# A change to a kernel

A Trainium2 kernel in raw Bass. Each change is traced through the code before it is run; then its result is given, and at the end why.

## The inputs

From the reference program:

~~~python
kernel_name = 'mk_cond_resid_d1_seqx_r2_4d1124'
_drawn_inputs = setup_inputs
def setup_inputs(seed: int=0):
    np.random.seed(seed)
    _w = jnp.asarray
    def _rec_inputs():
        import jax
        import jax.numpy as jnp
        _rk = jax.random.key(seed)
        x = 8.748e-05 + 1 * jax.random.normal(jax.random.fold_in(_rk, 1), (8, 512, 1024), jnp.float32)
        _lenS = 512 - jax.random.randint(jax.random.fold_in(_rk, 7), (8,), 0, max(1, 512 // 4) + 1, jnp.int32)
        _lenS2 = 512 - jax.random.randint(jax.random.fold_in(_rk, 8), (8,), 0, max(1, 512 // 4) + 1, jnp.int32)
        cond_2048 = -9.80646e-05 + 1.00041 * jax.random.normal(jax.random.fold_in(_rk, 11), (8, 1024), jnp.float32)
        return (x, cond_2048)
    x, cond_2048 = _rec_inputs()
    def _L0_cond_setup():
        import jax, jax.numpy as jnp
        import numpy as np
        DT = 0.01
        EPSILON = 0.08
        ALPHA = 0.7
        BETA = 0.8
        CLAMP = 20.0
        B, T, N = (128, 128, 1024)
        def _derivative(q, p, drive, coupling, bias):
            i_couple = jnp.tanh(q) @ coupling.T
            dq = q - q ** 3 / 3.0 - p + drive + i_couple + bias
            dp = EPSILON * (q + ALPHA - BETA * p)
            return (dq, dp)
        def _rk4_step(q, p, drive, coupling, bias):
            dq1, dp1 = _derivative(q, p, drive, coupling, bias)
            dq2, dp2 = _derivative(q + 0.5 * DT * dq1, p + 0.5 * DT * dp1, drive, coupling, bias)
            dq3, dp3 = _derivative(q + 0.5 * DT * dq2, p + 0.5 * DT * dp2, drive, coupling, bias)
            dq4, dp4 = _derivative(q + DT * dq3, p + DT * dp3, drive, coupling, bias)
            q_next = q + DT / 6.0 * (dq1 + 2 * dq2 + 2 * dq3 + dq4)
            p_next = p + DT / 6.0 * (dp1 + 2 * dp2 + 2 * dp3 + dp4)
            q_next = jnp.clip(q_next, -CLAMP, CLAMP)
            p_next = jnp.clip(p_next, -CLAMP, CLAMP)
            return (q_next, p_next)
        key = jax.random.key(seed)
        k1, k2, k3, k4 = jax.random.split(key, 4)
        return {'q0': jax.random.normal(k1, (B, N), dtype=jnp.float32), 'p0': jax.random.normal(k2, (B, N), dtype=jnp.float32), 'input_drive_seq': jax.random.normal(k3, (B, T, N), dtype=jnp.float32), 'coupling': jax.random.normal(k4, (N, N), dtype=jnp.float32) * 0.01, 'bias': jnp.zeros((N,), dtype=jnp.float32)}
    _L0_cond_all = _L0_cond_setup()
    _L0_cond_in = {k: v for k, v in _L0_cond_all.items() if k in ('coupling', 'bias')}
    del _L0_cond_all
    return {'x': x, 'cond_2048': cond_2048, 'L0_cond_coupling': _L0_cond_in['coupling'], 'L0_cond_bias': _L0_cond_in['bias']}
def setup_inputs(seed=0):
    import zlib
    import numpy as np
    out = dict(_drawn_inputs(seed))
    spreads = {'L0_cond_bias': (0.0, 0.1)}
    factors = {}
    for name, (base, spread) in spreads.items():
        noise = np.random.default_rng([zlib.crc32(name.encode()), seed]).standard_normal(out[name].shape)
        drawn = base * np.exp(spread * noise) if base else spread * noise
        out[name] = jnp.asarray(drawn.astype(out[name].dtype))
    for name, factor in factors.items():
        out[name] = (out[name] * factor).astype(out[name].dtype)
    return out
~~~

## The kernel

This version passes the check below.

~~~python
from contextlib import ExitStack
import concourse.bass as bass
from concourse import mybir
F32 = mybir.dt.float32
BF16 = mybir.dt.bfloat16
ALU = mybir.AluOpType
ACT = mybir.ActivationFunctionType
AX_X = mybir.AxisListType.X
DT = 0.01
EPSILON = 0.08
ALPHA = 0.7
BETA = 0.8
CLAMP = 20.0
P = 128
PARTS = 3
STAGES = 4
AHEAD = [0.5 * DT, 0.5 * DT, DT, DT / 6.0]
def build(nc: bass.Bass, x, cond, coupling, bias, out):
    B, T, N = x.shape
    CH = N // P
    GROUPS = [(0, 3), (3, 5), (5, CH)]
    G = len(GROUPS)
    LANES = 32
    W = CH * B
    STEPS = P // B
    BLOCKS = T // STEPS
    HALF = 512
    assert P % B == 0 and T % STEPS == 0 and N % HALF == 0 and N == 2 * HALF
    x_rows = x.rearrange("b (k t) n -> k t b n", t=STEPS)
    out_rows = out.rearrange("b (k t) n -> k t b n", t=STEPS)
    def rows(tile):
        return tile[:, :]
    ctx = ExitStack()
    with ctx:
        def sbuf(name, shape, dtype=F32):
            return ctx.enter_context(nc.sbuf_tensor(name, shape, dtype))
        def psum(name, cols=HALF):
            return ctx.enter_context(nc.psum_tensor(name, [P, cols], F32))
        def sem(name):
            return ctx.enter_context(nc.semaphore(name))
        identity = sbuf("identity", [P, P])
        ones = sbuf("ones", [P, P])
        coupling_rows = sbuf("coupling_rows", [P, CH, N])
        cond_rows = sbuf("cond_rows", [B, N])
        bias_rows = sbuf("bias_rows", [CH, P])
        bias_col = sbuf("bias_col", [P, CH])
        whole = [sbuf(f"whole{i}", [P, HALF]) for i in range(2)]
        left = [sbuf(f"left{i}", [P, HALF]) for i in range(2)]
        weights = [sbuf(f"weights{k}", [P, CH, N], BF16) for k in range(PARTS)]
        act_words = sbuf("act_words", [P, CH, PARTS, B])
        act_parts = act_words[:, :, :, :].rearrange("p c k b -> p (c k b)").bitcast(BF16)
        Q = [sbuf(f"Q{s}", [P, CH, B]) for s in range(STAGES)]
        R = [sbuf(f"R{s}", [P, CH, B]) for s in range(STAGES)]
        drive_less_p = [sbuf(f"drive_less_p{s}", [P, CH, B]) for s in range(STAGES)]
        ahead = [sbuf(f"ahead{s}", [P, CH, B]) for s in range(STAGES)]
        current = [sbuf(f"current{s}", [P, CH, B]) for s in range(STAGES)]
        square = [sbuf(f"square{s}", [P, CH, B]) for s in range(STAGES)]
        third = [sbuf(f"third{s}", [P, CH, B]) for s in range(STAGES)]
        cubic = [sbuf(f"cubic{s}", [P, CH, B]) for s in range(STAGES)]
        known = [sbuf(f"known{s}", [P, CH, B]) for s in range(STAGES)]
        base = [sbuf(f"base{s}", [P, CH, B]) for s in range(STAGES)]
        unclipped = sbuf("unclipped", [P, CH, B])
        v_turned = sbuf("v_turned", [P, CH, LANES])
        v_current = sbuf("v_current", [P, CH, B])
        dp_part = [sbuf(f"dp_part{s}", [P, CH, B]) for s in range(STAGES)]
        dp = [sbuf(f"dp{s}", [P, CH, B]) for s in range(STAGES)]
        dp_mid = sbuf("dp_mid", [P, CH, B])
        dp_twice = sbuf("dp_twice", [P, CH, B])
        dp_most = sbuf("dp_most", [P, CH, B])
        dp_all = sbuf("dp_all", [P, CH, B])
        p_step = [sbuf(f"p_step{s}", [P, CH, B]) for s in range(STAGES)]
        p_unclipped = sbuf("p_unclipped", [P, CH, B])
        dq_part = [sbuf(f"dq_part{s}", [P, CH, B]) for s in range(STAGES - 1)]
        dq = [sbuf(f"dq{s}", [P, CH, B]) for s in range(STAGES - 1)]
        dq_mid = sbuf("dq_mid", [P, CH, B])
        dq_three = sbuf("dq_three", [P, CH, B])
        dq_most = sbuf("dq_most", [P, CH, B])
        x_in = [sbuf(f"x_in{i}", [P, N]) for i in range(2)]
        x_out = [sbuf(f"x_out{i}", [P, N]) for i in range(2)]
        drive = [sbuf(f"drive{i}", [P, STEPS, CH, B]) for i in range(2)]
        trace = [sbuf(f"trace{i}", [P, CH, STEPS, B]) for i in range(2)]
        u_psum = [psum(f"u{g}") for g in range(G)]
        v_psum = psum("v", CH * LANES)
        in_psum = [psum("in_low"), psum("in_high")]
        out_psum = [psum("out_low"), psum("out_high")]
        ones_made, identity_made = sem("ones_made"), sem("identity_made")
        coupling_loaded, small_loaded = sem("coupling_loaded"), sem("small_loaded")
        turned, turned_copied = sem("turned"), sem("turned_copied")
        left_made, weights_made = sem("left_made"), sem("weights_made")
        start_turned, bias_ready, v_cleared = sem("start_turned"), sem("bias_ready"), sem("v_cleared")
        x_loaded = [sem(f"x_loaded{i}") for i in range(2)]
        x_again = [sem(f"x_again{i}") for i in range(2)]
        stored = [sem(f"stored{i}") for i in range(2)]
        drive_turned, drive_ready = sem("drive_turned"), sem("drive_ready")
        trace_done, trace_turned, out_added = sem("trace_done"), sem("trace_turned"), sem("out_added")
        u_ready, u_taken = sem("u_ready"), sem("u_taken")
        v_ready, v_turned_ready, v_current_ready = sem("v_ready"), sem("v_turned_ready"), sem("v_current_ready")
        q_ready, q_unclipped = sem("q_ready"), sem("q_unclipped")
        tanh_ready, rest_ready, parts_ready = sem("tanh_ready"), sem("rest_ready"), sem("parts_ready")
        square_ready, third_ready, cubic_ready = sem("square_ready"), sem("third_ready"), sem("cubic_ready")
        known_ready = sem("known_ready")
        ahead_ready, base_ready = sem("ahead_ready"), sem("base_ready")
        drive_less_p_ready, p_ready = sem("drive_less_p_ready"), sem("p_ready")
        dp_part_ready, dp_ready, p_step_ready = sem("dp_part_ready"), sem("dp_ready"), sem("p_step_ready")
        dp_mid_ready, dp_twice_ready, dp_most_ready = sem("dp_mid_ready"), sem("dp_twice_ready"), sem("dp_most_ready")
        dp_all_ready, p_unclipped_ready = sem("dp_all_ready"), sem("p_unclipped_ready")
        dq_part_ready, dq_ready, dq_mid_ready = sem("dq_part_ready"), sem("dq_ready"), sem("dq_mid_ready")
        dq_three_ready, dq_most_ready = sem("dq_three_ready"), sem("dq_most_ready")
        block = ctx.enter_context(nc.Block())
        def for_blocks(eng, run):
            run(0, 0, True, False)
            run(1, 1, True, False)
            with eng.Fori(1, BLOCKS // 2 - 1) as pair:
                run(pair * 2, 0, True, True, pair)
                run(pair * 2 + 1, 1, True, True, pair)
            run(BLOCKS - 2, 0, True, True)
            run(BLOCKS - 1, 1, False, True)
        def counts(eng, b, t, s):
            n = (b * STEPS + t) * STAGES + s
            values = [eng.snap(n * G + i) for i in range(1, 2 * G + 1)]
            return values[:G], values[G:]
        def upper(words):
            return words.bitcast(BF16)[:, 1::2]
        @block.sync
        def _(eng):
            for c in range(CH):
                eng.dma_start(coupling_rows[:, c, :], coupling[c * P:(c + 1) * P, :]).then_inc(coupling_loaded, 16)
            eng.dma_start(cond_rows[:, :], cond).then_inc(small_loaded, 16)
            eng.dma_start(bias_rows[:, :], bias.rearrange("(c p) -> c p", p=P)).then_inc(small_loaded, 16)
            for k in range(2):
                eng.dma_start(rows(x_in[k]), x_rows[k]).then_inc(x_loaded[k], 16)
            def store(b, slot):
                eng.wait_ge(out_added, b * 2 + 3)
                eng.dma_start(out_rows[b], rows(x_out[slot])).then_inc(stored[slot], 16)
            def run(b, slot, has_next, has_done, pair=None):
                if pair is None:
                    pair = b // 2
                if has_done:
                    store(b - 2, slot)
                    eng.wait_ge(stored[slot], pair * 16)
                eng.dma_start(rows(x_out[slot]), x_rows[b]).then_inc(x_again[slot], 16)
                if not (isinstance(b, int) and b >= BLOCKS - 2):
                    eng.wait_ge(drive_turned, b + 1)
                    eng.dma_start(rows(x_in[slot]), x_rows[b + 2]).then_inc(x_loaded[slot], 16)
            for_blocks(eng, run)
            for slot in range(2):
                store(BLOCKS - 2 + slot, slot)
            for slot in range(2):
                eng.wait_ge(stored[slot], 16 * (BLOCKS // 2))
        @block.tensor
        def _(eng):
            def turn_drive(b, slot, pair):
                eng.wait_ge(x_loaded[slot], pair * 16 + 16)
                if not (isinstance(b, int) and b == 0):
                    eng.wait_ge(drive_ready, b * CH)
                for c in range(CH):
                    mm = eng.transpose(in_psum[c * P // HALF][:, c * P % HALF:c * P % HALF + P],
                                       x_in[slot][:, c * P:(c + 1) * P], identity[:, :])
                mm.then_inc(drive_turned, 1)
            def turn_trace(b, slot):
                eng.wait_ge(trace_done, (b + 1) * STEPS)
                eng.wait_ge(out_added, b * 2 + 1)
                for c in range(CH):
                    mm = eng.transpose(out_psum[c * P // HALF][:, c * P % HALF:c * P % HALF + P],
                                       trace[slot][:, c, :, :].rearrange("p t b -> p (t b)"), identity[:, :])
                mm.then_inc(trace_turned, 1)
            def products_by_targets(targets, sources):
                (a, z), bank = GROUPS[targets], u_psum[targets]
                for m in range(a, z):
                    at = (m - a) * PARTS * B
                    for g in sources:
                        for k in range(*GROUPS[g]):
                            for w in range(PARTS):
                                mm = eng.matmul(bank[:, at:at + PARTS * B],
                                                weights[w][:, k, m * P:(m + 1) * P], parts(k),
                                                start=(m, g, k, w) == (a, 1, GROUPS[1][0], 0),
                                                stop=False, skip_group_check=True)
                return mm
            def products_by_lanes(g):
                a, z = GROUPS[g]
                for k in range(a, z):
                    for w in range(PARTS):
                        targets = weights[w][:, k, :].rearrange("p (c j i) -> p c j i", j=P // LANES, i=LANES)
                        for j in range(P // LANES):
                            mm = eng.matmul(v_psum[j * LANES:j * LANES + PARTS * B, :], parts(k),
                                            targets[:, :, j, :], start=(k, w) == (a, 0),
                                            stop=(k, w) == (z - 1, PARTS - 1), tile_position=(0, j * LANES))
                return mm
            def parts(k):
                return act_parts[:, k * 2 * PARTS * B + 1:(k + 1) * 2 * PARTS * B:2]
            eng.wait_ge(identity_made, 1)
            eng.wait_ge(coupling_loaded, 16 * CH)
            for n in range(2 * CH):
                k, h = n // 2, n % 2
                if n >= 2:
                    eng.wait_ge(turned_copied, n - 1)
                for m in range(HALF // P):
                    mm = eng.transpose(in_psum[h][:, m * P:(m + 1) * P],
                                       coupling_rows[:, h * HALF // P + m, k * P:(k + 1) * P], identity[:, :])
                mm.then_inc(turned, 1)
            eng.wait_ge(small_loaded, 32)
            for c in range(CH):
                eng.transpose(out_psum[0][:, c * B:(c + 1) * B], cond_rows[:, c * P:(c + 1) * P],
                              identity[0:B, 0:B])
            eng.transpose(out_psum[1][:, 0:CH], bias_rows[:, :], identity[0:CH, 0:CH]).then_inc(start_turned, 1)
            eng.wait_ge(turned_copied, 2 * CH)
            turn_drive(0, 0, 0)
            eng.wait_ge(weights_made, 2 * CH * PARTS)
            eng.wait_ge(v_cleared, 1)
            def run(b, slot, has_next, has_done, pair=None):
                if pair is None:
                    pair = b // 2
                if has_next:
                    turn_drive(b + 1, 1 - slot, pair + slot)
                if has_done:
                    turn_trace(b - 2, slot)
                with eng.Fori(0, STEPS * STAGES) as s:
                    n = b * (STEPS * STAGES) + s
                    c = [eng.snap(n * G + i) for i in range(1, G + 1)]
                    eng.wait_ge(parts_ready, c[0])
                    products_by_lanes(0).then_inc(v_ready, G)
                    for g in range(1, G):
                        eng.wait_ge(parts_ready, c[g])
                        mm = products_by_targets(0, [g])
                    mm.then_inc(u_ready, 1)
                    products_by_targets(2, [1])
                    products_by_targets(1, [1, 2]).then_inc(u_ready, 1)
                    products_by_targets(2, [2]).then_inc(u_ready, 1)
            for_blocks(eng, run)
            for slot in range(2):
                turn_trace(BLOCKS - 2 + slot, slot)
        @block.scalar
        def _(eng):
            def take_drive(b, slot):
                eng.wait_ge(drive_turned, b + 1)
                for c in range(CH):
                    eng.activation(drive[slot][:, :, c, :],
                                   in_psum[c * P // HALF][:, c * P % HALF:c * P % HALF + P]
                                   .rearrange("p (t b) -> p t b", b=B),
                                   ACT.Identity, bias=bias_col[:, c:c + 1]).then_inc(drive_ready, 1)
            def tanh(g, q):
                a, z = GROUPS[g]
                eng.activation(act_words[:, a:z, 0, :], q[:, a:z, :], ACT.Tanh).then_inc(tanh_ready, 1)
            for n in range(2 * CH):
                eng.wait_ge(turned, n + 1)
                if n >= 2:
                    eng.wait_ge(weights_made, PARTS * (n - 1))
                eng.copy(whole[n % 2][:, :], in_psum[n % 2][:, :]).then_inc(turned_copied, 1)
            eng.wait_ge(q_ready, G)
            for g in range(G):
                tanh(g, Q[0])
            eng.wait_ge(bias_ready, 1)
            take_drive(0, 0)
            def run(b, slot, has_next, has_done, pair=None):
                if has_next:
                    take_drive(b + 1, 1 - slot)
                with eng.Fori(0, STEPS) as t:
                    for s in range(STAGES):
                        now, then = counts(eng, b, t, s)
                        eng.wait_ge(q_ready, now[-1])
                        eng.activation(square[s][:, :, :], Q[s][:, :, :], ACT.Square).then_inc(square_ready, G)
                        for g in range(G):
                            eng.wait_ge(q_ready, then[g])
                            tanh(g, Q[(s + 1) % STAGES])
                    eng.copy(trace[slot][:, :, bass.ds(t, 1), :].rearrange("p c o b -> p (c o) b"),
                             Q[0][:, :, :]).then_inc(trace_done, 1)
            for_blocks(eng, run)
        @block.gpsimd
        def _(eng):
            eng.memset(ones[:, :], 1.0).then_inc(ones_made, 1)
            eng.wait_ge(ones_made, 1)
            eng.affine_select(identity[:, :], ones[:, :], [[-1, P]], ALU.is_equal, 0.0, base=0,
                              channel_multiplier=1).then_inc(identity_made, 1)
            eng.wait_ge(q_ready, G)
            eng.tensor_copy(R[0][:, :, :], Q[0][:, :, :]).then_inc(p_ready, G)
            def run(b, slot, has_next, has_done, pair=None):
                with eng.Fori(0, STEPS) as t:
                    drive_now = drive[slot][:, bass.ds(t, 1), :, :].rearrange("p o c b -> p (o c) b")
                    def less_p(s, count):
                        eng.wait_ge(p_ready, count)
                        eng.tensor_tensor(drive_less_p[s][:, :, :], drive_now, R[s][:, :, :],
                                          ALU.subtract).then_inc(drive_less_p_ready, G)
                    for s in range(STAGES):
                        if s > 0:
                            before = now[-1]
                        now, then = counts(eng, b, t, s)
                        if s == 0:
                            eng.wait_ge(drive_ready, b * CH + CH)
                            less_p(0, now[-1])
                        else:
                            eng.wait_ge(u_taken, before)
                            eng.wait_ge(dq_part_ready, now[-1])
                            eng.tensor_tensor(dq[s - 1][:, :, :], dq_part[s - 1][:, :, :],
                                              current[s - 1][:, :, :], ALU.add)\
                               .then_inc(dq_ready, 2 * G if s == 1 else G)
                        if s == 3:
                            eng.wait_ge(dq_ready, now[-1])
                            eng.tensor_tensor(dq_mid[:, :, :], dq[1][:, :, :], dq[2][:, :, :],
                                              ALU.add).then_inc(dq_mid_ready, STAGES * G)
                            eng.wait_ge(dp_twice_ready, now[-1])
                            eng.tensor_tensor(dp_most[:, :, :], dp_twice[:, :, :], dp[0][:, :, :],
                                              ALU.add).then_inc(dp_most_ready, STAGES * G)
                        eng.wait_ge(p_ready, now[-1])
                        eng.tensor_scalar(dp_part[s][:, :, :], R[s][:, :, :], -BETA, ALPHA,
                                          ALU.mult, ALU.add).then_inc(dp_part_ready, G)
                        eng.wait_ge(dp_part_ready, now[-1])
                        eng.wait_ge(q_ready, now[-1])
                        eng.tensor_tensor(dp[s][:, :, :], dp_part[s][:, :, :], Q[s][:, :, :],
                                          ALU.add).then_inc(dp_ready, G)
                        eng.wait_ge(dp_ready, now[-1])
                        if s < 3:
                            eng.tensor_scalar(p_step[s][:, :, :], dp[s][:, :, :], EPSILON * AHEAD[s], None,
                                              ALU.mult).then_inc(p_step_ready, G)
                            eng.wait_ge(p_step_ready, now[-1])
                            eng.tensor_tensor(R[s + 1][:, :, :], p_step[s][:, :, :], R[0][:, :, :],
                                              ALU.add).then_inc(p_ready, G)
                            less_p(s + 1, then[-1])
                            eng.wait_ge(known_ready, now[-1])
                            eng.tensor_tensor(dq_part[s][:, :, :], known[s][:, :, :],
                                              drive_less_p[s][:, :, :], ALU.add)\
                               .then_inc(dq_part_ready, 2 * G if s == 0 else G)
                        if s == 2:
                            eng.tensor_tensor(dp_mid[:, :, :], dp[1][:, :, :], dp[2][:, :, :],
                                              ALU.add).then_inc(dp_mid_ready, STAGES * G)
                            eng.wait_ge(dp_mid_ready, now[-1])
                            eng.tensor_scalar(dp_twice[:, :, :], dp_mid[:, :, :], 2.0, None,
                                              ALU.mult).then_inc(dp_twice_ready, STAGES * G)
                        if s == 3:
                            eng.wait_ge(dp_most_ready, now[-1])
                            eng.tensor_tensor(dp_all[:, :, :], dp_most[:, :, :], dp[3][:, :, :],
                                              ALU.add).then_inc(dp_all_ready, STAGES * G)
                            eng.wait_ge(dp_all_ready, now[-1])
                            eng.tensor_scalar(p_step[3][:, :, :], dp_all[:, :, :], EPSILON * AHEAD[3], None,
                                              ALU.mult).then_inc(p_step_ready, G)
                            eng.wait_ge(p_step_ready, now[-1])
                            eng.tensor_tensor(p_unclipped[:, :, :], p_step[3][:, :, :], R[0][:, :, :],
                                              ALU.add).then_inc(p_unclipped_ready, STAGES * G)
                            eng.wait_ge(p_unclipped_ready, now[-1])
                            eng.tensor_scalar(R[0][:, :, :], p_unclipped[:, :, :], -CLAMP, CLAMP,
                                              ALU.max, ALU.min).then_inc(p_ready, G)
            for_blocks(eng, run)
        @block.vector
        def _(eng):
            def split_rest(g, count):
                a, z = GROUPS[g]
                def halves(k):
                    return act_words[:, a:z, k, :].bitcast(BF16)[:, :, 1::2]
                eng.wait_ge(tanh_ready, count)
                eng.tensor_tensor(act_words[:, a:z, 1, :], act_words[:, a:z, 0, :], halves(0),
                                  ALU.subtract).then_inc(rest_ready, 1)
                eng.wait_ge(rest_ready, count)
                eng.tensor_tensor(act_words[:, a:z, 2, :], act_words[:, a:z, 1, :], halves(1),
                                  ALU.subtract).then_inc(parts_ready, 1)
            for n in range(2 * CH):
                k, h = n // 2, n % 2
                tile = (slice(None), k, slice(h * HALF, (h + 1) * HALF))
                eng.wait_ge(turned_copied, n + 1)
                eng.tensor_copy(weights[0][tile], upper(whole[h][:, :])).then_inc(weights_made, 1)
                eng.tensor_tensor(left[h][:, :], whole[h][:, :], upper(whole[h][:, :]),
                                  ALU.subtract).then_inc(left_made, 1)
                eng.wait_ge(left_made, n + 1)
                eng.tensor_copy(weights[1][tile], upper(left[h][:, :])).then_inc(weights_made, 1)
                eng.tensor_tensor(weights[2][tile], left[h][:, :], upper(left[h][:, :]),
                                  ALU.subtract).then_inc(weights_made, 1)
            eng.wait_ge(start_turned, 1)
            eng.memset(v_psum[:, :], 0.0).then_inc(v_cleared, 1)
            for a, z in GROUPS:
                eng.tensor_copy(Q[0][:, a:z, :], out_psum[0][:, a * B:z * B].rearrange("p (c b) -> p c b", b=B))\
                   .then_inc(q_ready, 1)
            eng.tensor_copy(bias_col[:, :], out_psum[1][:, 0:CH]).then_inc(bias_ready, 1)
            eng.wait_ge(bias_ready, 1)
            eng.sem_inc(out_added, 1)
            for g in range(G):
                split_rest(g, g + 1)
            def run(b, slot, has_next, has_done, pair=None):
                if pair is None:
                    pair = b // 2
                if has_done:
                    eng.wait_ge(x_again[slot], pair * 16)
                    eng.wait_ge(trace_turned, b - 1)
                    for h in range(2):
                        part = x_out[slot][:, h * HALF:(h + 1) * HALF]
                        eng.tensor_tensor(part, out_psum[h][:, :], part, ALU.add).then_inc(out_added, 1)
                with eng.Fori(0, STEPS) as t:
                    for s in range(STAGES):
                        now, then = counts(eng, b, t, s)
                        eng.wait_ge(square_ready, now[-1])
                        eng.scalar_tensor_tensor(third[s][:, :, :], square[s][:, :, :], -1.0 / 3.0, Q[s][:, :, :],
                                                 ALU.mult, ALU.mult).then_inc(third_ready, G)
                        if s < 3:
                            eng.wait_ge(drive_less_p_ready, now[-1])
                            eng.scalar_tensor_tensor(ahead[s][:, :, :], drive_less_p[s][:, :, :], AHEAD[s],
                                                     Q[0][:, :, :], ALU.mult, ALU.add).then_inc(ahead_ready, G)
                        else:
                            eng.wait_ge(dq_mid_ready, now[-1])
                            eng.scalar_tensor_tensor(dq_three[:, :, :], dq_mid[:, :, :], 2.0, dq[0][:, :, :],
                                                     ALU.mult, ALU.add).then_inc(dq_three_ready, STAGES * G)
                        eng.wait_ge(third_ready, now[-1])
                        eng.tensor_tensor(cubic[s][:, :, :], third[s][:, :, :], Q[s][:, :, :],
                                          ALU.add).then_inc(cubic_ready, G)
                        if s == 3:
                            eng.wait_ge(drive_less_p_ready, now[-1])
                            eng.wait_ge(dq_three_ready, now[-1])
                            eng.tensor_tensor(dq_most[:, :, :], dq_three[:, :, :], drive_less_p[3][:, :, :],
                                              ALU.add).then_inc(dq_most_ready, STAGES * G)
                        eng.wait_ge(v_ready, now[-1])
                        eng.transpose(v_turned[:, :, :].rearrange("p c r -> p (c r)"), v_psum[:, :])\
                           .then_inc(v_turned_ready, G)
                        if s == 3:
                            eng.wait_ge(dq_most_ready, now[-1])
                            eng.scalar_tensor_tensor(ahead[3][:, :, :], dq_most[:, :, :], AHEAD[3],
                                                     Q[0][:, :, :], ALU.mult, ALU.add).then_inc(ahead_ready, G)
                        eng.wait_ge(v_turned_ready, now[-1])
                        eng.tensor_reduce(v_current[:, :, :],
                                          v_turned[:, :, 0:PARTS * B].rearrange("p c (k b) -> p c b k", k=PARTS),
                                          AX_X, ALU.add).then_inc(v_current_ready, G)
                        eng.wait_ge(cubic_ready, now[-1])
                        eng.wait_ge(v_current_ready, now[-1])
                        eng.tensor_tensor(known[s][:, :, :], cubic[s][:, :, :], v_current[:, :, :],
                                          ALU.add).then_inc(known_ready, G)
                        eng.wait_ge(known_ready, now[-1])
                        eng.wait_ge(ahead_ready, now[-1])
                        eng.scalar_tensor_tensor(base[s][:, :, :], known[s][:, :, :], AHEAD[s], ahead[s][:, :, :],
                                                 ALU.mult, ALU.add).then_inc(base_ready, G)
                        for g, (a, z) in enumerate(GROUPS):
                            eng.wait_ge(u_ready, now[g])
                            eng.tensor_reduce(current[s][:, a:z, :],
                                              u_psum[g][:, 0:(z - a) * PARTS * B]
                                              .rearrange("p (c k b) -> p c b k", k=PARTS, b=B),
                                              AX_X, ALU.add).then_inc(u_taken, 1)
                            eng.wait_ge(u_taken, now[g])
                            if g == 0:
                                eng.wait_ge(base_ready, now[-1])
                            if s < 3:
                                eng.scalar_tensor_tensor(Q[s + 1][:, a:z, :], current[s][:, a:z, :], AHEAD[s],
                                                         base[s][:, a:z, :], ALU.mult, ALU.add)\
                                   .then_inc(q_ready, 1)
                            else:
                                first = g == 0
                                eng.scalar_tensor_tensor(unclipped[:, a:z, :], current[s][:, a:z, :], AHEAD[s],
                                                         base[s][:, a:z, :], ALU.mult, ALU.add)\
                                   .then_inc(q_unclipped, (STAGES - 1) * G + 1 if first else 1)
                                eng.wait_ge(q_unclipped, now[g])
                                eng.tensor_scalar(Q[0][:, a:z, :], unclipped[:, a:z, :], -CLAMP, CLAMP,
                                                  ALU.max, ALU.min).then_inc(q_ready, 1)
                            split_rest(g, then[g])
            for_blocks(eng, run)
            for slot in range(2):
                eng.wait_ge(x_again[slot], 16 * (BLOCKS // 2))
                eng.wait_ge(trace_turned, BLOCKS - 1 + slot)
                for h in range(2):
                    part = x_out[slot][:, h * HALF:(h + 1) * HALF]
                    eng.tensor_tensor(part, out_psum[h][:, :], part, ALU.add).then_inc(out_added, 1)
_INS = ["x", "cond_2048", "L0_cond_coupling", "L0_cond_bias"]
def kernel(**inputs):
    import numpy as np
    import concourse.bacc as bacc
    from concourse.bass_utils import run_bass_kernel_spmd
    nc = bacc.Bacc("TRN2", target_bir_lowering=False, num_devices=1)
    arrays = {f"in_{name}": np.ascontiguousarray(inputs[name]) for name in _INS}
    aps = [nc.dram_tensor(name, a.shape, mybir.dt.from_np(a.dtype), kind="ExternalInput").ap()
           for name, a in arrays.items()]
    out = nc.dram_tensor("out", inputs["x"].shape, F32, kind="ExternalOutput").ap()
    build(nc, *aps, out)
    return run_bass_kernel_spmd(nc, [arrays], core_ids=[0]).results[0]["out"]
~~~

## The check

Each version is built for the chip and then run in the instruction-level simulator with its race detector on. The run must end, and the outputs must be finite and agree with the reference within bounds. A version can fail by a data race, a semaphore race, a deadlock, NaN or inf, wrong values, a read of memory that it has not written, or a refusal by the build. The simulator fills memory that was never written with NaN and refuses most reads of bytes that still belong to an earlier tile. The race detector takes semaphore waits and drains, with what follows from them, as order. Queue order serves between TensorE's matmuls and transposes, except in the row-tile case below; on another engine it does not order a compute instruction's write after an earlier compute instruction's read, whatever the distance. It also counts as data races, when nothing orders them, two engines on one PSUM bank and 32-partition quadrant, reads included; two matmuls from different row tiles of one tiling mode into one bank and quadrant; and two Pool instructions in which different Q7 cores both read or both write the same 16 partitions, the cores being counted from each operand's start partition. A wait on an engine's compute instruction covers its earlier compute instructions. Most reads of SBUF or PSUM bytes last written under another tensor's name are refused, padding included.

## Change 1, to the kernel above

~~~diff
--- before.py
+++ after.py
@@ -57,11 +57,11 @@
         square = [sbuf(f"square{s}", [P, CH, B]) for s in range(STAGES)]
         third = [sbuf(f"third{s}", [P, CH, B]) for s in range(STAGES)]
         cubic = [sbuf(f"cubic{s}", [P, CH, B]) for s in range(STAGES)]
-        known = [sbuf(f"known{s}", [P, CH, B]) for s in range(STAGES)]
+        base_part = [sbuf(f"base_part{s}", [P, CH, B]) for s in range(STAGES)]
         base = [sbuf(f"base{s}", [P, CH, B]) for s in range(STAGES)]
         unclipped = sbuf("unclipped", [P, CH, B])
         v_turned = sbuf("v_turned", [P, CH, LANES])
-        v_current = sbuf("v_current", [P, CH, B])
+        v_current = [sbuf(f"v_current{s}", [P, CH, B]) for s in range(STAGES)]
         dp_part = [sbuf(f"dp_part{s}", [P, CH, B]) for s in range(STAGES)]
         dp = [sbuf(f"dp{s}", [P, CH, B]) for s in range(STAGES)]
         dp_mid = sbuf("dp_mid", [P, CH, B])
@@ -71,10 +71,11 @@
         p_step = [sbuf(f"p_step{s}", [P, CH, B]) for s in range(STAGES)]
         p_unclipped = sbuf("p_unclipped", [P, CH, B])
         dq_part = [sbuf(f"dq_part{s}", [P, CH, B]) for s in range(STAGES - 1)]
+        dq_most = [sbuf(f"dq_most{s}", [P, CH, B]) for s in range(STAGES - 1)]
         dq = [sbuf(f"dq{s}", [P, CH, B]) for s in range(STAGES - 1)]
         dq_mid = sbuf("dq_mid", [P, CH, B])
         dq_three = sbuf("dq_three", [P, CH, B])
-        dq_most = sbuf("dq_most", [P, CH, B])
+        dq_four = sbuf("dq_four", [P, CH, B])
         x_in = [sbuf(f"x_in{i}", [P, N]) for i in range(2)]
         x_out = [sbuf(f"x_out{i}", [P, N]) for i in range(2)]
         drive = [sbuf(f"drive{i}", [P, STEPS, CH, B]) for i in range(2)]
@@ -98,14 +99,14 @@
         q_ready, q_unclipped = sem("q_ready"), sem("q_unclipped")
         tanh_ready, rest_ready, parts_ready = sem("tanh_ready"), sem("rest_ready"), sem("parts_ready")
         square_ready, third_ready, cubic_ready = sem("square_ready"), sem("third_ready"), sem("cubic_ready")
-        known_ready = sem("known_ready")
+        base_part_ready, dq_most_ready = sem("base_part_ready"), sem("dq_most_ready")
         ahead_ready, base_ready = sem("ahead_ready"), sem("base_ready")
         drive_less_p_ready, p_ready = sem("drive_less_p_ready"), sem("p_ready")
         dp_part_ready, dp_ready, p_step_ready = sem("dp_part_ready"), sem("dp_ready"), sem("p_step_ready")
         dp_mid_ready, dp_twice_ready, dp_most_ready = sem("dp_mid_ready"), sem("dp_twice_ready"), sem("dp_most_ready")
         dp_all_ready, p_unclipped_ready = sem("dp_all_ready"), sem("p_unclipped_ready")
         dq_part_ready, dq_ready, dq_mid_ready = sem("dq_part_ready"), sem("dq_ready"), sem("dq_mid_ready")
-        dq_three_ready, dq_most_ready = sem("dq_three_ready"), sem("dq_most_ready")
+        dq_three_ready, dq_four_ready = sem("dq_three_ready"), sem("dq_four_ready")
         block = ctx.enter_context(nc.Block())
         def for_blocks(eng, run):
             run(0, 0, True, False)
@@ -238,9 +239,10 @@
                                    in_psum[c * P // HALF][:, c * P % HALF:c * P % HALF + P]
                                    .rearrange("p (t b) -> p t b", b=B),
                                    ACT.Identity, bias=bias_col[:, c:c + 1]).then_inc(drive_ready, 1)
-            def tanh(g, q):
+            def tanh_and_square(g, s):
                 a, z = GROUPS[g]
-                eng.activation(act_words[:, a:z, 0, :], q[:, a:z, :], ACT.Tanh).then_inc(tanh_ready, 1)
+                eng.activation(act_words[:, a:z, 0, :], Q[s][:, a:z, :], ACT.Tanh).then_inc(tanh_ready, 1)
+                eng.activation(square[s][:, a:z, :], Q[s][:, a:z, :], ACT.Square).then_inc(square_ready, 1)
             for n in range(2 * CH):
                 eng.wait_ge(turned, n + 1)
                 if n >= 2:
@@ -248,7 +250,7 @@
                 eng.copy(whole[n % 2][:, :], in_psum[n % 2][:, :]).then_inc(turned_copied, 1)
             eng.wait_ge(q_ready, G)
             for g in range(G):
-                tanh(g, Q[0])
+                tanh_and_square(g, 0)
             eng.wait_ge(bias_ready, 1)
             take_drive(0, 0)
             def run(b, slot, has_next, has_done, pair=None):
@@ -257,11 +259,9 @@
                 with eng.Fori(0, STEPS) as t:
                     for s in range(STAGES):
                         now, then = counts(eng, b, t, s)
-                        eng.wait_ge(q_ready, now[-1])
-                        eng.activation(square[s][:, :, :], Q[s][:, :, :], ACT.Square).then_inc(square_ready, G)
                         for g in range(G):
                             eng.wait_ge(q_ready, then[g])
-                            tanh(g, Q[(s + 1) % STAGES])
+                            tanh_and_square(g, (s + 1) % STAGES)
                     eng.copy(trace[slot][:, :, bass.ds(t, 1), :].rearrange("p c o b -> p (c o) b"),
                              Q[0][:, :, :]).then_inc(trace_done, 1)
             for_blocks(eng, run)
@@ -289,8 +289,8 @@
                             less_p(0, now[-1])
                         else:
                             eng.wait_ge(u_taken, before)
-                            eng.wait_ge(dq_part_ready, now[-1])
-                            eng.tensor_tensor(dq[s - 1][:, :, :], dq_part[s - 1][:, :, :],
+                            eng.wait_ge(dq_most_ready, now[-1])
+                            eng.tensor_tensor(dq[s - 1][:, :, :], dq_most[s - 1][:, :, :],
                                               current[s - 1][:, :, :], ALU.add)\
                                .then_inc(dq_ready, 2 * G if s == 1 else G)
                         if s == 3:
@@ -315,8 +315,8 @@
                             eng.tensor_tensor(R[s + 1][:, :, :], p_step[s][:, :, :], R[0][:, :, :],
                                               ALU.add).then_inc(p_ready, G)
                             less_p(s + 1, then[-1])
-                            eng.wait_ge(known_ready, now[-1])
-                            eng.tensor_tensor(dq_part[s][:, :, :], known[s][:, :, :],
+                            eng.wait_ge(cubic_ready, now[-1])
+                            eng.tensor_tensor(dq_part[s][:, :, :], cubic[s][:, :, :],
                                               drive_less_p[s][:, :, :], ALU.add)\
                                .then_inc(dq_part_ready, 2 * G if s == 0 else G)
                         if s == 2:
@@ -325,6 +325,12 @@
                             eng.wait_ge(dp_mid_ready, now[-1])
                             eng.tensor_scalar(dp_twice[:, :, :], dp_mid[:, :, :], 2.0, None,
                                               ALU.mult).then_inc(dp_twice_ready, STAGES * G)
+                        if s < 3:
+                            eng.wait_ge(dq_part_ready, now[-1])
+                            eng.wait_ge(v_current_ready, now[-1])
+                            eng.tensor_tensor(dq_most[s][:, :, :], dq_part[s][:, :, :],
+                                              v_current[s][:, :, :], ALU.add)\
+                               .then_inc(dq_most_ready, 2 * G if s == 0 else G)
                         if s == 3:
                             eng.wait_ge(dp_most_ready, now[-1])
                             eng.tensor_tensor(dp_all[:, :, :], dp_most[:, :, :], dp[3][:, :, :],
@@ -351,6 +357,16 @@
                 eng.wait_ge(rest_ready, count)
                 eng.tensor_tensor(act_words[:, a:z, 2, :], act_words[:, a:z, 1, :], halves(1),
                                   ALU.subtract).then_inc(parts_ready, 1)
+            def make_third(g, s, count):
+                a, z = GROUPS[g]
+                eng.wait_ge(square_ready, count)
+                eng.scalar_tensor_tensor(third[s][:, a:z, :], square[s][:, a:z, :], -1.0 / 3.0, Q[s][:, a:z, :],
+                                         ALU.mult, ALU.mult).then_inc(third_ready, 1)
+            def make_cubic(g, s, count):
+                a, z = GROUPS[g]
+                eng.wait_ge(third_ready, count)
+                eng.tensor_tensor(cubic[s][:, a:z, :], third[s][:, a:z, :], Q[s][:, a:z, :],
+                                  ALU.add).then_inc(cubic_ready, 1)
             for n in range(2 * CH):
                 k, h = n // 2, n % 2
                 tile = (slice(None), k, slice(h * HALF, (h + 1) * HALF))
@@ -372,6 +388,9 @@
             eng.sem_inc(out_added, 1)
             for g in range(G):
                 split_rest(g, g + 1)
+                make_third(g, 0, g + 1)
+            for g in range(G - 1):
+                make_cubic(g, 0, g + 1)
             def run(b, slot, has_next, has_done, pair=None):
                 if pair is None:
                     pair = b // 2
@@ -384,9 +403,6 @@
                 with eng.Fori(0, STEPS) as t:
                     for s in range(STAGES):
                         now, then = counts(eng, b, t, s)
-                        eng.wait_ge(square_ready, now[-1])
-                        eng.scalar_tensor_tensor(third[s][:, :, :], square[s][:, :, :], -1.0 / 3.0, Q[s][:, :, :],
-                                                 ALU.mult, ALU.mult).then_inc(third_ready, G)
                         if s < 3:
                             eng.wait_ge(drive_less_p_ready, now[-1])
                             eng.scalar_tensor_tensor(ahead[s][:, :, :], drive_less_p[s][:, :, :], AHEAD[s],
@@ -395,33 +411,31 @@
                             eng.wait_ge(dq_mid_ready, now[-1])
                             eng.scalar_tensor_tensor(dq_three[:, :, :], dq_mid[:, :, :], 2.0, dq[0][:, :, :],
                                                      ALU.mult, ALU.add).then_inc(dq_three_ready, STAGES * G)
-                        eng.wait_ge(third_ready, now[-1])
-                        eng.tensor_tensor(cubic[s][:, :, :], third[s][:, :, :], Q[s][:, :, :],
-                                          ALU.add).then_inc(cubic_ready, G)
+                        make_cubic(G - 1, s, now[-1])
                         if s == 3:
                             eng.wait_ge(drive_less_p_ready, now[-1])
                             eng.wait_ge(dq_three_ready, now[-1])
-                            eng.tensor_tensor(dq_most[:, :, :], dq_three[:, :, :], drive_less_p[3][:, :, :],
-                                              ALU.add).then_inc(dq_most_ready, STAGES * G)
+                            eng.tensor_tensor(dq_four[:, :, :], dq_three[:, :, :], drive_less_p[3][:, :, :],
+                                              ALU.add).then_inc(dq_four_ready, STAGES * G)
                         eng.wait_ge(v_ready, now[-1])
                         eng.transpose(v_turned[:, :, :].rearrange("p c r -> p (c r)"), v_psum[:, :])\
                            .then_inc(v_turned_ready, G)
                         if s == 3:
-                            eng.wait_ge(dq_most_ready, now[-1])
-                            eng.scalar_tensor_tensor(ahead[3][:, :, :], dq_most[:, :, :], AHEAD[3],
+                            eng.wait_ge(dq_four_ready, now[-1])
+                            eng.scalar_tensor_tensor(ahead[3][:, :, :], dq_four[:, :, :], AHEAD[3],
                                                      Q[0][:, :, :], ALU.mult, ALU.add).then_inc(ahead_ready, G)
                         eng.wait_ge(v_turned_ready, now[-1])
-                        eng.tensor_reduce(v_current[:, :, :],
+                        eng.tensor_reduce(v_current[s][:, :, :],
                                           v_turned[:, :, 0:PARTS * B].rearrange("p c (k b) -> p c b k", k=PARTS),
                                           AX_X, ALU.add).then_inc(v_current_ready, G)
                         eng.wait_ge(cubic_ready, now[-1])
+                        eng.wait_ge(ahead_ready, now[-1])
+                        eng.scalar_tensor_tensor(base_part[s][:, :, :], cubic[s][:, :, :], AHEAD[s],
+                                                 ahead[s][:, :, :], ALU.mult, ALU.add).then_inc(base_part_ready, G)
                         eng.wait_ge(v_current_ready, now[-1])
-                        eng.tensor_tensor(known[s][:, :, :], cubic[s][:, :, :], v_current[:, :, :],
-                                          ALU.add).then_inc(known_ready, G)
-                        eng.wait_ge(known_ready, now[-1])
-                        eng.wait_ge(ahead_ready, now[-1])
-                        eng.scalar_tensor_tensor(base[s][:, :, :], known[s][:, :, :], AHEAD[s], ahead[s][:, :, :],
-                                                 ALU.mult, ALU.add).then_inc(base_ready, G)
+                        eng.wait_ge(base_part_ready, now[-1])
+                        eng.scalar_tensor_tensor(base[s][:, :, :], v_current[s][:, :, :], AHEAD[s],
+                                                 base_part[s][:, :, :], ALU.mult, ALU.add).then_inc(base_ready, G)
                         for g, (a, z) in enumerate(GROUPS):
                             eng.wait_ge(u_ready, now[g])
                             eng.tensor_reduce(current[s][:, a:z, :],
@@ -443,7 +457,10 @@
                                 eng.wait_ge(q_unclipped, now[g])
                                 eng.tensor_scalar(Q[0][:, a:z, :], unclipped[:, a:z, :], -CLAMP, CLAMP,
                                                   ALU.max, ALU.min).then_inc(q_ready, 1)
+                            if g > 0:
+                                make_cubic(g - 1, (s + 1) % STAGES, then[g - 1])
                             split_rest(g, then[g])
+                            make_third(g, (s + 1) % STAGES, then[g])
             for_blocks(eng, run)
             for slot in range(2):
                 eng.wait_ge(x_again[slot], 16 * (BLOCKS // 2))
~~~

### Trace

1. The hunks in order.
 - SBUF: `known` becomes `base_part`; `v_current` grows from one to four; `dq_most` becomes three tiles; the old single becomes `dq_four`. All are [P, CH, B] F32, 256 bytes per partition.
 - Semaphores: `known_ready` goes; `base_part_ready` and `dq_four_ready` come; `dq_most_ready` changes meaning.
 - ScalarE: `tanh` becomes `tanh_and_square` per group; the whole-tile Square and its `q_ready` wait go.
 - Pool: dq is made from `dq_most[s-1]`; `dq_part[s]` reads `cubic[s]` under `cubic_ready`; a new add makes `dq_most[s]` for s < 3.
 - VectorE: `make_third` and `make_cubic` per group, run ahead into the next stage; `base` is built through `base_part`.

2. Space and legality. Six more 256-byte tiles add 1536 bytes per partition, far from any limit: the largest tiles are `weights` (48 KiB) and `coupling_rows` (32 KiB), with 40 KiB in `cond_rows`, `x_in`, `x_out`, `drive` and `trace` beside modest others. The semaphore count rises by one, to about 53 of 256 on the core, of which some are reserved. The new Pool add has SBUF operands only, so the PSUM ban is not touched.

3. Square counts. Setup gives `square_ready` 1, 2, 3. In stage n, group g waits for `q_ready` at `then[g]` = (n+1)*3 + g + 1 and raises `square_ready` to that same value. `make_third(g, (s+1) % STAGES, then[g])` waits for exactly it. At n = 0: 4, 5, 6; at n = 5: 19, 20, 21. In the last stage ScalarE still makes the extra squares, so VectorE's last thirds are fed. No deadlock here.

4. Does the earlier Square overwrite bytes still being read? `square[s]` was last read by `make_third` a whole time step earlier; the `q_ready` increment that ScalarE waits for comes from a later VectorE instruction, and a wait covers earlier ones. Closed.

5. Third and cubic counts. Setup makes `third_ready` 3 and `cubic_ready` 2. Stage 0 runs `make_cubic(2, 0, 3)`, giving 3, then at its end cubics 4 and 5 wait for thirds 4 and 5. Stage 1 opens with `make_cubic(2, 1, 6)`. Each wait names its own producer. `third[s]` is rewritten only after `eng.wait_ge(cubic_ready, now[-1])` has covered the old readers.

6. Can VectorE overwrite `cubic[s]` or `v_current[s]` while Pool still reads them, now that Pool is a reader? `cubic[0]` groups 0 and 1 are rewritten at the end of stage 3. VectorE has by then passed `eng.wait_ge(dq_mid_ready, now[-1])`, and Pool issues `dq_mid` after every `dq_part` and `dq_most` of stages 0 to 2. The wait covers those reads. Closed for both names.

7. Does Pool see `drive_less_p[s]` in `dq_part[s]`, with `known_ready` gone? `cubic_ready` at `now[-1]` needs `make_cubic(G - 1, s, ...)`, which VectorE issues after its wait on `drive_less_p_ready` at `now[-1]` for s < 3. The order is carried across.

8. VectorE's base chain. `base_part` waits for `cubic_ready` and `ahead_ready`; `base` waits for `v_current_ready` and `base_part_ready`, each raised by G a stage. `v_turned` is rewritten after the wait on `v_current_ready` covered its reader. `dq_four` is waited for at `now[-1]` after an increment of 4G, at s = 3 only. These close.

9. `dq_most_ready` rises by 2G, G, G in a step. With G = 3, in step 0 it stands at 6, 9, 12 after s = 0, 1, 2. Its waits sit one stage later, at s = 1, 2, 3, for 6, 9, 12. Each matches its producer.

10. Next is the new wait on `dq_part_ready`, which also rises by 2G, G, G. That doubled first increment suited a wait placed one stage later. The new wait stands in the same stage as the producer: `eng.wait_ge(dq_part_ready, now[-1])`. Does it still name its producer?
 - s = 0: before 0, after 6; the wait is for 3. It is met only by `dq_part[0]`.
 - s = 1: before 6, after 9; the wait is for 6. It was already met by `dq_part[0]`.
 - s = 2: before 9, after 12; the wait is for 9. Already met by `dq_part[1]`.
 In step t every value gains 12t, so s = 1 and s = 2 fail to wait in every step.

11. Does anything else order `dq_part[s]` before `dq_most[s]`? At s = 2, `dp_mid` is issued after `dq_part[2]`, and `eng.wait_ge(dp_mid_ready, now[-1])` follows; that wait covers the earlier Pool instruction, so s = 2 is ordered. At s = 1 neither `if s == 2` nor `if s == 3` applies, and the only other wait is on `v_current_ready`. VectorE's `v_current[1]` follows from `v_ready` and from `drive_less_p_ready` of `less_p(1)`, issued in Pool's stage 0 before even `dq_part[0]`. Nothing in that chain depends on `dq_part[1]`.

12. So Pool writes `dq_part[1]` and then reads it in the next instruction with no effective wait between them. Does queue order on Pool serve? The Trainium skill's GPSIMD page says that completion gates only what waits on the semaphore and that consecutive Pool instructions are not a barrier between cores. Its stale-read warning concerns partitions of another core, and here each core reads its own, so the chip may well give right values; but the check takes only waits and drains as order outside TensorE. The rest of Pool guards each such read, for example `dp_part_ready` before `dp[s]`.

13. Weighing. Counts terminate, and no unwritten name is read. The one fault is the write of `dq_part[1]` against its read in `dq_most[1]`, unordered in the first time step and every later one. The forecast is a data race reported on `dq_part1` between two Pool instructions; the remaining doubt is whether the detector grants Pool order to a read just after a write.

Verdict before the run: it fails with a data race (chance of passing: 8 in 100).

### Result

The version failed with a data race.

~~~text
RaceCondition: Single-core race (core 0)
READ(dq_part1) without proper synchronization with prior op WRITE(dq_part1) which is Pool instruction #24, but this READ is only synchronized with Pool instructions through #22.
Prior Instruction I-2211 :  PL TensorTensor out=[dt.float32@dq_part1_set:[[64, 128], [1, 64]]] in=[dt.float32@cubic1_set:[[64, 128], [1, 64]], dt.float32@drive_less_p1_set:[[64, 128], [1, 64]]] op=AluOpType.add  update:S[dq_part_ready]+=3
Current Instruction I-2214 :  PL TensorTensor out=[dt.float32@dq_most1_set:[[64, 128], [1, 64]]] in=[dt.float32@dq_part1_set:[[64, 128], [1, 64]], dt.float32@v_current1_set:[[64, 128], [1, 64]]] op=AluOpType.add  update:S[dq_most_ready]+=3
~~~

## Trying a fix

Step 10 found this: Pool's wait at s = 1 is already met by the doubled increment of `dq_part[0]`. The message's WRITE is Pool instruction #24, `dq_part1`, while the READ making `dq_most1` is synchronized only through #22. The repair is to make each same-stage wait need its own producer.

~~~diff
--- before.py
+++ after.py
@@ -319,5 +319,5 @@
                             eng.tensor_tensor(dq_part[s][:, :, :], cubic[s][:, :, :],
                                               drive_less_p[s][:, :, :], ALU.add)\
-                               .then_inc(dq_part_ready, 2 * G if s == 0 else G)
+                               .then_inc(dq_part_ready, 2 * G if s == 2 else G)
                         if s == 2:
                             eng.tensor_tensor(dp_mid[:, :, :], dp[1][:, :, :], dp[2][:, :, :],
~~~

In step t `dq_part_ready` now stands at 12t + 3, 12t + 6 and 12t + 12 after its three producers. The waits are for 12t + 3, 12t + 6 and 12t + 9, so each needs its own producer. The total stays 12 a step, so later steps keep in line. No other wait uses this semaphore, and `dq_most_ready` rightly keeps its doubled first increment. The remaining risk is a second fault in the regrouped cubic chain that the first one hid. Chance of passing: 91 in 100.

The patched version passed the check.

The run confirms that the patch cures the fault: all three waits on `dq_part_ready` now need their own producers, and the total still rises by 12 a step. It adds no wait, although the one at s = 2 repeats an order that `dp_mid_ready` already gave, and it gives up no part of the change. The simulator alone bears this out, as the patched version was not run on a chip.

## Why change 1 failed

The deciding rule is the check's: between compute instructions outside TensorE, queue order does not stand in for a wait or a drain. Before the change, the wait on `dq_part_ready` stood one stage after its producer, where the doubled first increment suited it. Whether a chip is harmed stays unclear: the Trainium skill's GPSIMD page warns of partitions written by a different core, and here both operands start alike, so each core reads its own share.

The trace in hindsight. The forecast was right, and by the right cause. Steps 10 and 11 decided it: the first by recounting the semaphore against its waits, the second by finding that `dp_mid_ready` orders s = 2 and that nothing orders s = 1.

Step 2 is false in "with 40 KiB in `cond_rows`, `x_in`, `x_out`, `drive` and `trace`": these are 4 + 8 + 8 + 8 + 8 = 36 KiB. Its "to about 53 of 256" is also off: the passing kernel has 53 semaphores and the changed one 54. Step 5 is loose in "Stage 1 opens with `make_cubic(2, 1, 6)`": `ahead[1]` and its wait on `drive_less_p_ready` come first, as step 7 needs. None of these touches the verdict.

The failing run settles step 13's doubt: the detector does not grant Pool order to a read just after a write. The pass of the patched version shows that this fault hid no second one. No step rested on left-out lines.

To carry over. When a wait moves to another stage, recount its semaphore before and after the producer in each stage: an increment doubled to suit a later wait can satisfy the moved one a stage early.
